# A change to a kernel

A Trainium2 kernel in raw Bass. Each change is traced through the code before it is run; then its result is given, and at the end why.

## The inputs

The reference program's inputs, by name, type and shape:

~~~text
L0_attn_hidden_states: float32 [1, 2048, 128]
L0_attn_Wq: float32 [128, 128]
L0_attn_bq: float32 [128]
L0_attn_Wk: float32 [128, 128]
L0_attn_bk: float32 [128]
L0_attn_Wv: float32 [128, 128]
L0_attn_bv: float32 [128]
L0_ffn_Wg: float32 [8, 128, 128]
L0_ffn_Wu: float32 [8, 128, 128]
L0_ffn_Wd: float32 [8, 128, 128]
L0_ffn_Wr: float32 [128, 8]
L0_ffn_temperature: float32 [1]
L0_c: float32 [1, 128]
L0_wmod: float32 [128, 768]
~~~

## The kernel

This version passes the check below. Parts that the changes do not touch are left out, as marked.

~~~python
from contextlib import ExitStack
import numpy as np
import concourse.bass as bass
from concourse import mybir
F32 = mybir.dt.float32
BF16 = mybir.dt.bfloat16
ACT = mybir.ActivationFunctionType
ALU = mybir.AluOpType
AX_X = mybir.AxisListType.X
P = 128
D = 128
S = 2048
H = 16
HD = D // H
NT = S // P
BANK = 512
NB = S // BANK
TPB = BANK // P
E = 8
EI = 128
EPS = 1e-5
SCALE = 1.0 / float(np.sqrt(np.float32(HD)))
SPLITS = 3
BLOCK = HD * SPLITS
# ... lines 25 to 35 stand in the diff
    return k - RING if k >= RING else {0: -2, 1: -1, 2: -3}[k]
def adaln_block(nc, x, wq, bq, wk, bk, wv, bv, wg, wu, wd, wr, temp, c, wmod, cos_t, sin_t, ident, tri, out):
    with ExitStack() as ctx:
        def sb(name, shape, dt=F32):
            return ctx.enter_context(nc.sbuf_tensor(name, shape, dt))
        def sem(name):
            return ctx.enter_context(nc.semaphore(name))
        split_dram = nc.dram_tensor("qk_split_scratch", [2, D, SPLITS, S], BF16).ap()
# ... lines 44 to 50 stand in the diff
        ones_row = sb("ones_row", [1, P])
        wmod_sb = sb("wmod_sb", [P, 6 * D])
        cs = sb("cs", [P, 8])
        silu_b = sb("silu_b", [P, P])
        mod = sb("mod", [P, 6])
        gate_raw = sb("gate_raw", [P, 2, D])
        gate_sgn = sb("gate_sgn", [P, 2, D])
        gate_abs = sb("gate_abs", [P, 2, D])
        gate = sb("gate", [P, 2, D])
        wg_sb = sb("wg_sb", [P, E, EI])
        wu_sb = sb("wu_sb", [P, E, EI])
        wd_sb = sb("wd_sb", [P, E, D])
        wr_sb = sb("wr_sb", [P, E])
        temp_sb = sb("temp_sb", [P, 2])
        tri_sb = sb("tri_sb", [P, E, E])
        stats = sb("stats", [P, NT, 6])
        mv = sb("mv", [P, NT, 2])
        var_e = sb("var_e", [P, NT])
        mhalf = sb("mhalf", [P, NT])
        rstd = sb("rstd", [P, NT])
        z_sb = sb("z_sb", [P, NT, D])
        hT = sb("hT", [P, S])
        v_sb = sb("v_sb", [P, NT, D])
        parts = sb("parts", [P, 2, SPLITS, S], BF16)
# ... lines 75 to 80 left out
        m_part = sb("m_part", [P, 2, NT, NB])
# ... lines 82 to 85 left out
        cx = sb("cx", [P, BANK])
        rsum = sb("rsum", [P, TPB, NB])
        ctx_sb = sb("ctx_sb", [P, NT, D])
        cos_sb, sin_sb = probs[:, 0, :], probs[:, 1, :]
        qk_f = probs[:, 2, :]
        qk_t = probs[:, 3, :]
        rt = sb("rt", [P, 14, NT * E])
        cmp = sb("cmp", [P, 2, NT * E * E])
        rs2 = sb("rs2", [P, 8, NT])
        sg = [probs[:, 0, i * BANK:(i + 1) * BANK] for i in range(2)]
# ... lines 96 to 102 stand in the diff
        mod_in = sem("mod_in")
        t_in = sem("t_in")
        f_in = sem("f_in")
# ... lines 106 to 113 stand in the diff
        zT = sem("zT")
        hT_ok = sem("hT_ok")
        w_rot = sem("w_rot")
        col_mm = sem("col_mm")
# ... lines 118 to 124 stand in the diff
        rope = sem("rope")
        part1 = sem("part1")
        rest1 = sem("rest1")
        part2 = sem("part2")
        part3 = sem("part3")
# ... lines 130 to 135 stand in the diff
        m_full = sem("m_full")
        m_done = sem("m_done")
        pv_done = sem("pv_done")
        m_ready = sem("m_ready")
        mT_mm = sem("mT_mm")
        mT_ok = sem("mT_ok")
        cx_ok = sem("cx_ok")
# ... lines 143 to 149 stand in the diff
        zT2 = sem("zT2")
        hT2_ok = sem("hT2_ok")
        log_mm = sem("log_mm")
        sig_in = sem("sig_in")
# ... lines 154 to 160 stand in the diff
        down_mm = sem("down_mm")
        comb_ok = sem("comb_ok")
        y_ok = sem("y_ok")
# ... lines 164 to 168 left out
        def operand_rows(sp, dst_q, dst_k, b, h, done):
            h8 = h * HD
            qs = split_dram[0, bass.ds(h8, HD)] if not isinstance(h, int) else split_dram[0, h8:h8 + HD]
            ks = split_dram[1, bass.ds(h8, HD)] if not isinstance(h, int) else split_dram[1, h8:h8 + HD]
            for i in range(SPLITS):
                rows = slice(i * BLOCK, (i + 1) * BLOCK)
                sp.dma_start(dst_q[rows, b, :],
                             qs[:, i:i + 1, :].broadcast_to([HD, SPLITS, S])).then_inc(done, 16)
                sp.dma_start(dst_k[rows, b, :], ks.rearrange("d j n -> (d j) n")).then_inc(done, 16)
        SET = 2 * SPLITS * 16
        @block.sync
# ... lines 180 to 186 stand in the diff
            sp.dma_start(wu_sb[:], wu.rearrange("e d i -> d e i")).then_inc(f_in, 16)
            sp.dma_start(wd_sb[:], wd.rearrange("e i d -> i e d")).then_inc(f_in, 16)
# ... lines 189 to 200 stand in the diff
            operand_rows(sp, e_q, e_k, 0, 0, sete[0])
            def shift_rows(h, b):
                sp.wait_ge(mT_ok, h + 1)
                sp.dma_start(e_q[SHIFT_ROW:SHIFT_ROW + SPLITS, b, :].rearrange("i (t p) -> i t p", p=P),
                             mT[:]).then_inc(shift[b], 16)
            shift_rows(0, 0)
            def pair(p, first=False, last=False):
                if not last:
                    sp.wait_ge(m_done, (2 * p + 1) * NT * NB)
                    operand_rows(sp, m_q, m_k, 0, 2 * p + 2, setm[0])
                if not first:
                    sp.wait_ge(pv_done, 2 * p * NT)
                operand_rows(sp, e_q, e_k, 1, 2 * p + 1, sete[1])
                shift_rows(2 * p + 1, 1)
                if not last:
                    sp.wait_ge(m_done, (2 * p + 2) * NT * NB)
                    operand_rows(sp, m_q, m_k, 1, 2 * p + 3, setm[1])
                    sp.wait_ge(pv_done, (2 * p + 1) * NT)
                    operand_rows(sp, e_q, e_k, 0, 2 * p + 2, sete[0])
                    shift_rows(2 * p + 2, 0)
            pair(0, first=True)
            with sp.Fori(1, H // 2 - 1) as p:
                pair(p)
            pair(H // 2 - 1, last=True)
            sp.wait_ge(out_ok, NB)
            for i in range(NB):
                t = slice(i * TPB, (i + 1) * TPB)
                sp.dma_start(out[0].rearrange("(t p) d -> p t d", p=P)[:, t, :], o_sb[:, t, :]).then_inc(y_ok, 16)
            sp.wait_ge(y_ok, 16 * NB)
        @block.gpsimd
# ... lines 231 to 239 stand in the diff
                    (m_split[:], 0.0), (v_head[:], 0.0), (v_head[:, :, :, HD:HD + 1], 1.0)]
# ... lines 241 to 247 stand in the diff
                    if not first:
                        pool.wait_ge(pv_done, (h - 1) * NT)
                    src = v_sb[:, :, h * HD:(h + 1) * HD] if isinstance(h, int) else v_sb[:, :, bass.ds(h * HD, HD)]
                    nc.gpsimd.tensor_copy(v_head[:, b, :, 0:HD], src).then_inc(vh_ok, 1)
            pair(0, first=True)
# ... lines 253 to 289 stand in the diff
            act.wait_ge(part3, 2 * NB)
            shift_copy(0)
# ... lines 292 to 298 stand in the diff
                        act.wait_ge(shift[1 - b], 16 * (p + 1))
                        nc.scalar.copy(mT[:], ps[0:SPLITS * NT, AUX, 0:P // 2].bitcast(BF16)).then_inc(mT_ok, 1)
                    if not first or k >= PSLOTS:
                        act.wait_ge(pv_done, step - PSLOTS + 1)
                    for j in range(NB):
                        q = 4 * k + j
                        act.wait_ge(s_full, p * PAIR * NB + q + 1)
                        nc.scalar.activation(probs[:, k % PSLOTS, j * BANK:(j + 1) * BANK],
                                             ps[:, EB + q % RING, :], ACT.Exp, scale=SCALE).then_inc(p_done, 1)
                    if k % NT == 0 and not (first and k == 0):
# ... lines 309 to 312 left out
                        nc.scalar.copy(cx[:], ps[:, ACC, :]).then_inc(cx_ok, 1)
            pair(0, first=True)
            with act.Fori(1, H // 2 - 1) as p:
                pair(p)
            pair(H // 2 - 1, last=True)
# ... lines 318 to 337 stand in the diff
            def link(ins):
                count[0] += 1
# ... lines 340 to 415 stand in the diff
                if not first:
                    dve.wait_ge(mT_mm, h)
                chain(nc.vector.tensor_reduce(m_neg[:], m_part[:, b], AX_X, ALU.max, negate=True), h, 0)
                chain(nc.vector.tensor_copy(m_split[:, 0:NT], m_neg[:]), h, 1)
                chain(nc.vector.tensor_tensor(m_rest[:], m_neg[:], m_split[:, 0:NT], ALU.subtract), h, 2)
                chain(nc.vector.tensor_copy(m_split[:, NT:2 * NT], m_rest[:]), h, 3)
                nc.vector.tensor_tensor(m_split[:, 2 * NT:3 * NT], m_rest[:], m_split[:, NT:2 * NT],
                                        ALU.subtract).then_inc(m_ready, 1)
# ... lines 424 to 445 stand in the diff
                        normalise(2 * p + k // NT - 1)
            pair(0, first=True)
            with dve.Fori(1, H // 2 - 1) as p:
                pair(p)
            pair(H // 2 - 1, last=True)
# ... lines 451 to 477 stand in the diff
            link(nc.vector.reciprocal(rt[:, 3], rt[:, 2]))
            lower = float(0.5 - np.log(4.0 / 3.0))
            center = float(1.0 / np.e)
            link(nc.vector.tensor_scalar(rt[:, 0], rt[:, 3], -center, None, ALU.add))
            link(nc.vector.tensor_scalar(rt[:, 1], rt[:, 0], -1.0, None, ALU.mult))
            nc.vector.tensor_tensor(rt[:, 4], rt[:, 0], rt[:, 1], ALU.max).then_inc(wexp_in, 1)
            link(nc.vector.tensor_scalar(rt[:, 7], rt[:, 3], lower, None, ALU.is_ge))
            link(nc.vector.tensor_scalar(rt[:, 8], rt[:, 3], 0.5, None, ALU.is_le))
            link(nc.vector.tensor_tensor(rt[:, 7], rt[:, 7], rt[:, 8], ALU.mult))
            dve.wait_ge(wexp, 2)
            link(nc.vector.tensor_tensor(rt[:, 9], rt[:, 5], rt[:, 7], ALU.mult))
            link(nc.vector.tensor_reduce(rs2[:, 0], te(9), AX_X, ALU.add))
            link(nc.vector.tensor_scalar(rs2[:, 1], rs2[:, 0], 1e-8, None, ALU.is_lt))
            link(nc.vector.tensor_scalar(rs2[:, 2], rs2[:, 1], -1.0, 1.0, ALU.mult, ALU.add))
            mine = te(6).unsqueeze(3).broadcast_to([P, NT, E, E])
            other = te(6).unsqueeze(2).broadcast_to([P, NT, E, E])
            cm = [cmp[:, i].rearrange("p (t a b) -> p t a b", a=E, b=E) for i in range(2)]
            link(nc.vector.tensor_tensor(cm[0], other, mine, ALU.is_gt))
            link(nc.vector.tensor_tensor(cm[1], other, mine, ALU.is_equal))
            link(nc.vector.tensor_tensor(cm[1], cm[1], tri_sb[:].unsqueeze(1).broadcast_to([P, NT, E, E]), ALU.mult))
            link(nc.vector.tensor_tensor(cmp[:, 0], cmp[:, 0], cmp[:, 1], ALU.add))
            link(nc.vector.tensor_reduce(rt[:, 10], cmp[:, 0].rearrange("p (t b) -> p t b", b=E), AX_X, ALU.add))
            link(nc.vector.tensor_scalar(rt[:, 11], rt[:, 10], 2.0, None, ALU.is_lt))
            link(nc.vector.tensor_tensor(rt[:, 11], rt[:, 11], rt[:, 6], ALU.mult))
            link(nc.vector.tensor_reduce(rs2[:, 3], te(11), AX_X, ALU.add))
            link(nc.vector.tensor_scalar(rs2[:, 3], rs2[:, 3], 1e-8, None, ALU.max))
            link(nc.vector.reciprocal(rs2[:, 4], rs2[:, 3]))
            link(nc.vector.tensor_tensor(te(11), te(11), wide(rs2[:, 4]), ALU.mult))
            link(nc.vector.tensor_tensor(te(11), te(11), wide(rs2[:, 1]), ALU.mult))
            link(nc.vector.tensor_tensor(te(9), te(9), wide(rs2[:, 2]), ALU.mult))
            link(nc.vector.tensor_tensor(rt[:, 9], rt[:, 9], rt[:, 11], ALU.add))
            link(nc.vector.tensor_reduce(rs2[:, 5], te(9), AX_X, ALU.add))
            link(nc.vector.tensor_scalar(rs2[:, 5], rs2[:, 5], 1e-8, None, ALU.max))
            link(nc.vector.reciprocal(rs2[:, 6], rs2[:, 5]))
            link(nc.vector.tensor_tensor(te(12), te(9), wide(rs2[:, 6]), ALU.mult))
            def combine(n):
                dve.wait_ge(down_mm, n + 1)
                if n >= 1:
                    dve.wait_ge(comb_ok, TPB * n)
                e, tb = n % E, n // E
                for c in range(TPB):
                    t = tb * TPB + c
                    src = ps[:, 4 + n % 2, c * D:(c + 1) * D]
                    wt = te(12)[:, t, e:e + 1]
                    if e == 0:
                        last = nc.vector.tensor_scalar(y_sb[:, t, :], src, wt, None, ALU.mult)
                    else:
                        last = nc.vector.scalar_tensor_tensor(y_sb[:, t, :], src, wt, y_sb[:, t, :], ALU.mult, ALU.add)
                    last.then_inc(comb_ok, 1)
                if e == E - 1:
                    dve.wait_ge(comb_ok, TPB * (n + 1))
                    t = slice(tb * TPB, (tb + 1) * TPB)
# ... lines 530 to 542 stand in the diff
            mm = nc.tensor.matmul
            pe.wait_ge(id_in, 16)
# ... lines 545 to 583 stand in the diff
                mm(ps[:, MB + n % RING, :], m_q[0:SCORE_ROWS, b, k * P:(k + 1) * P],
                   m_k[0:SCORE_ROWS, b, j * BANK:(j + 1) * BANK], start=True, stop=True).then_inc(m_full, 1)
            def shift_transpose(h, read=True):
# ... lines 587 to 589 left out
                nc.tensor.transpose(ps[:, AUX, 0:P // 2].bitcast(BF16), m_split[:], id_b[:]).then_inc(mT_mm, 1)
            def sums_transpose(h):
                pe.wait_ge(cx_ok, h + 1)
                pe.wait_ge(mT_ok, h + 2)
                for c in range(TPB):
                    last = nc.tensor.transpose(ps[:, AUX, c * P:(c + 1) * P], cx[:, c * P:(c + 1) * P], id_f[:])
                last.then_inc(cxT, 1)
# ... lines 597 to 610 stand in the diff
                kt = k % NT
                pe.wait_ge(p_done, (step + 1) * NB)
                for j in range(NB):
                    last = mm(ps[32 * j:32 * j + 32, ACC, :], v_head[:, b, kt, :],
                              probs[:, k % PSLOTS, j * BANK:(j + 1) * BANK], start=(kt == 0), stop=(kt == NT - 1))
                last.then_inc(pv_done, 1)
            def pair(p, first=False, last=False):
                for k in range(PAIR):
                    m = k + PRO
# ... lines 620 to 623 left out
                    do_max = not last or m < PAIR
                    if do_max and m % NT == 0:
                        pe.wait_ge(setm[(m // NT) % 2], SET * (p + m // PAIR + 1))
                    for j in range(NB):
                        q = NB * k + j
                        if not first or q >= RING:
                            pe.wait_ge(p_done, p * PAIR * NB + previous(q) + 1)
                        mm(ps[:, EB + q % RING, :], e_k[:, b, (k % NT) * P:(k % NT + 1) * P],
                           e_q[:, b, j * BANK:(j + 1) * BANK], start=True, stop=True).then_inc(s_full, 1)
                        if do_max:
                            score((m // NT) % 2, m % NT, j, q, (p * PAIR + PRO) * NB + previous(q) + 1)
                    if k == 0:
                        if not first:
                            values(p * PAIR - 1, PAIR - 1)
                    else:
                        if (k - 1) % NT == 0:
                            pe.wait_ge(vh_ok, 2 * p + b + 1)
                            if not first or b == 1:
                                pe.wait_ge(cx_ok, 2 * p + b)
# ... lines 643 to 649 stand in the diff
                pair(p)
            pair(H // 2 - 1, last=True)
            values(H * NT - 1, PAIR - 1)
            pe.wait_ge(cx_ok, H)
            pe.wait_ge(ctx_ok, H - 1)
# ... lines 655 to 669 stand in the diff
                    pe.wait_ge(comb_ok, TPB * (n - 1))
                for cc in range(TPB):
# ... lines 672 to 685 stand in the diff
def tables():
    pos = np.arange(S, dtype=np.float32)
    inv = np.power(10000.0, -2.0 * np.arange(HD // 2) / HD).astype(np.float32)
# ... lines 689 to 691 left out
    before = np.tril(np.ones((E, E), np.float32), -1)
    return {"cos": cos_t, "sin": sin_t, "ident": np.eye(P, dtype=np.float32),
            "tri": np.broadcast_to(before, (P, E, E)).copy()}
def kernel(**inputs):
# ... lines 696 to 702 left out
    args.append(nc.dram_tensor("out_0_dram", (1, S, D), F32, kind="ExternalOutput").ap())
# ... lines 704 to 706 left out
~~~

## The check

Each version is built for the chip and then run in the instruction-level simulator with its race detector on. The run must end, and the outputs must be finite and agree with the reference within bounds. A version can fail by a data race, a semaphore race, a deadlock, NaN or inf, wrong values, a read of memory that it has not written, or a refusal by the build. The simulator fills memory that was never written with NaN and refuses most reads of bytes that still belong to an earlier tile.

## Change 1, to the kernel above

~~~diff
--- before.py
+++ after.py
@@ -25,11 +25,12 @@
 ROWS = BLOCK * SPLITS
 SHIFT_ROW = 96
 SCORE_ROWS = SHIFT_ROW
-LEAD = 4
+LEAD = 3
 PRO = NT + LEAD
 PAIR = 2 * NT
 EB, MB, ACC, AUX = 0, 3, 6, 7
 RING = 3
+OFF = (PAIR - PRO) * 4 % RING
 PSLOTS = 4
 MOPS = 4
 def previous(k):
@@ -44,7 +45,8 @@
         ps = ctx.enter_context(nc.psum_tensor("ps", [P, 8, BANK], F32))
         x_sb = sb("x_sb", [P, NT, D])
         w_sb = sb("w_sb", [P, 5, D])
-        b_row = sb("b_row", [1, 5, D])
+        b_row = sb("b_row", [1, 4, D])
+        bv_all = sb("bv_all", [P, D])
         b_col = sb("b_col", [P, 4])
         id_f = sb("id_f", [P, P])
         id_b = sb("id_b", [P, P], BF16)
@@ -96,7 +98,7 @@
         hh = [probs[:, 1, i * BANK:(i + 1) * BANK] for i in range(2)]
         y_sb = probs[:, 2, :].rearrange("p (t d) -> p t d", d=D)
         o_sb = probs[:, 3, :].rearrange("p (t d) -> p t d", d=D)
-        x_in = sem("x_in")
+        x_in = [sem(f"x_in{n}") for n in range(NB)]
         w_in = sem("w_in")
         b_in = sem("b_in")
         c_in = sem("c_in")
@@ -106,8 +108,8 @@
         id_in = sem("id_in")
         ones = sem("ones")
         dch = sem("dch")
-        ach = sem("ach")
-        pch = sem("pch")
+        id_ok = sem("id_ok")
+        rsum_ok = sem("rsum_ok")
         stat_ok = sem("stat_ok")
         rstd_ok = sem("rstd_ok")
         z_ok = sem("z_ok")
@@ -118,7 +120,6 @@
         col_ok = sem("col_ok")
         mod_mm = sem("mod_mm")
         mod_ok = sem("mod_ok")
-        gate_mm = sem("gate_mm")
         silu_ok = sem("silu_ok")
         e1 = sem("e1")
         proj = sem("proj")
@@ -130,6 +131,8 @@
         split_out = sem("split_out")
         vproj = sem("vproj")
         v_ok = sem("v_ok")
+        bv_in = sem("bv_in")
+        vb_ok = sem("vb_ok")
         pad_ok = sem("pad_ok")
         s_full = sem("s_full")
         p_done = sem("p_done")
@@ -143,7 +146,6 @@
         cxT = sem("cxT")
         ctx_ok = sem("ctx_ok")
         vh_ok = sem("vh_ok")
-        x1_ok = sem("x1_ok")
         stat2_ok = sem("stat2_ok")
         rstd2_ok = sem("rstd2_ok")
         z2_ok = sem("z2_ok")
@@ -154,7 +156,6 @@
         sig_e = sem("sig_e")
         wexp_in = sem("wexp_in")
         wexp = sem("wexp")
-        route_ok = sem("route_ok")
         gu_mm = sem("gu_mm")
         silu_done = sem("silu_done")
         h_ok = sem("h_ok")
@@ -180,7 +181,7 @@
         def _(sp):
             for i in range(4):
                 t = slice(i * TPB, (i + 1) * TPB)
-                sp.dma_start(x_sb[:, t, :], x[0].rearrange("(t p) d -> p t d", p=P)[:, t, :]).then_inc(x_in, 16)
+                sp.dma_start(x_sb[:, t, :], x[0].rearrange("(t p) d -> p t d", p=P)[:, t, :]).then_inc(x_in[i], 16)
             sp.dma_start(cos_sb, cos_t).then_inc(t_in, 16)
             sp.dma_start(sin_sb, sin_t).then_inc(t_in, 16)
             sp.dma_start(wg_sb[:], wg.rearrange("e d i -> d e i")).then_inc(f_in, 16)
@@ -189,12 +190,13 @@
             sp.dma_start(wr_sb[:], wr).then_inc(f_in, 16)
             sp.dma_start(temp_sb[:, 0:1], temp.rearrange("(a b) -> a b", a=1).broadcast_to([P, 1])).then_inc(f_in, 16)
             sp.dma_start(tri_sb[:], tri).then_inc(f_in, 16)
-            for qk in range(2):
-                sp.wait_ge(part3, NB * (qk + 1))
-                sp.wait_ge(part2, NB * (qk + 1))
-                sp.wait_ge(part1, NB * (qk + 1))
-                sp.dma_start(split_dram[qk], parts[:, qk]).then_inc(split_out, 16)
-            sp.wait_ge(split_out, 32)
+            for i in range(2 * NB):
+                qk, col = i // NB, slice((i % NB) * BANK, (i % NB + 1) * BANK)
+                sp.wait_ge(part1, i + 1)
+                sp.wait_ge(part2, i + 1)
+                sp.wait_ge(part3, i + 1)
+                sp.dma_start(split_dram[qk, :, :, col], parts[:, qk, :, col]).then_inc(split_out, 16)
+            sp.wait_ge(split_out, 16 * 2 * NB)
             sp.wait_ge(pad_ok, 9)
             operand_rows(sp, m_q, m_k, 0, 0, setm[0])
             operand_rows(sp, m_q, m_k, 1, 1, setm[1])
@@ -231,9 +233,11 @@
         def _(pool):
             nc.gpsimd.memset(mhalf[:], -0.5).then_inc(pad_ok, 1)
             pool.wait_ge(pad_ok, 1)
-            pool.wait_ge(stat_ok, 1)
-            nc.gpsimd.tensor_tensor(rstd[:], var_e[:], mhalf[:], ALU.pow).then_inc(rstd_ok, 1)
-            pool.wait_ge(rstd_ok, 1)
+            for n in range(NB):
+                t = slice(n * TPB, (n + 1) * TPB)
+                pool.wait_ge(stat_ok, n + 1)
+                nc.gpsimd.tensor_tensor(rstd[:, t], var_e[:, t], mhalf[:, t], ALU.pow).then_inc(rstd_ok, 1)
+                pool.wait_ge(rstd_ok, n + 1)
             pads = [(m_q[64:96, :, :].bitcast(F32), 0.0), (m_k[64:96, :, :].bitcast(F32), 0.0),
                     (e_q[64:128, :, :].bitcast(F32), 0.0), (e_k[64:128, :, :].bitcast(F32), 0.0),
                     (e_k[SHIFT_ROW:SHIFT_ROW + SPLITS, :, :], 1.0),
@@ -241,7 +245,18 @@
             for n, (buf, value) in enumerate(pads):
                 nc.gpsimd.memset(buf, value).then_inc(pad_ok, 1)
                 pool.wait_ge(pad_ok, n + 2)
-            pool.wait_ge(v_ok, NB)
+            for i in range(2 * NB):
+                qk, col = i // NB, slice((i % NB) * BANK, (i % NB + 1) * BANK)
+                pool.wait_ge(part2, i + 1)
+                nc.gpsimd.tensor_tensor(parts[:, qk, 2, col], qk_t[:, col], parts[:, qk, 1, col],
+                                        ALU.subtract).then_inc(part3, 1)
+            pool.wait_ge(bv_in, 16)
+            for n in range(NB):
+                t = slice(n * TPB, (n + 1) * TPB)
+                pool.wait_ge(v_ok, n + 1)
+                nc.gpsimd.tensor_tensor(v_sb[:, t, :], v_sb[:, t, :],
+                                        bv_all[:].unsqueeze(1).broadcast_to([P, TPB, D]), ALU.add).then_inc(vb_ok, 1)
+            pool.wait_ge(vb_ok, NB)
             def pair(p, first=False, last=False):
                 for b in range(2):
                     h = 2 * p + b
@@ -253,37 +268,48 @@
             with pool.Fori(1, H // 2 - 1) as p:
                 pair(p)
             pair(H // 2 - 1, last=True)
-            pool.wait_ge(stat2_ok, 1)
-            nc.gpsimd.tensor_tensor(rstd[:], var_e[:], mhalf[:], ALU.pow).then_inc(rstd2_ok, 1)
+            for n in range(NB):
+                t = slice(n * TPB, (n + 1) * TPB)
+                pool.wait_ge(stat2_ok, n + 1)
+                nc.gpsimd.tensor_tensor(rstd[:, t], var_e[:, t], mhalf[:, t], ALU.pow).then_inc(rstd2_ok, 1)
         @block.scalar
         def _(act):
             act.dma_start(cs[:, 0:1], c.rearrange("a d -> d a")).then_inc(c_in, 16)
+            for i, b in ((0, bq), (2, bk)):
+                act.dma_start(b_row[0:1, i, :], b.rearrange("(a d) -> a d", a=1)).then_inc(b_in, 16)
+            for i, w in ((0, wq), (2, wk)):
+                act.dma_start(w_sb[:, i, :], w).then_inc(w_in, 16)
+            act.dma_start(id_f[:], ident).then_inc(id_in, 16)
             act.dma_start(wmod_sb[:], wmod).then_inc(mod_in, 16)
-            act.dma_start(id_f[:], ident).then_inc(id_in, 16)
-            for i, w in ((0, wq), (2, wk), (4, wv)):
-                act.dma_start(w_sb[:, i, :], w).then_inc(w_in, 16)
-            for i, b in ((0, bq), (2, bk), (4, bv)):
-                act.dma_start(b_row[0:1, i, :], b.rearrange("(a d) -> a d", a=1)).then_inc(b_in, 16)
+            act.dma_start(w_sb[:, 4, :], wv).then_inc(w_in, 16)
+            act.dma_start(bv_all[:], bv.rearrange("(a d) -> a d", a=1).broadcast_to([P, D])).then_inc(bv_in, 16)
             act.wait_ge(c_in, 16)
             nc.scalar.activation(cs[:, 1:2], cs[:, 0:1], ACT.Exp, scale=-1.0).then_inc(e1, 1)
             act.wait_ge(id_in, 16)
-            nc.scalar.copy(id_b[:], id_f[:]).then_inc(ach, 1)
+            nc.scalar.copy(id_b[:], id_f[:]).then_inc(id_ok, 1)
             act.wait_ge(mod_ok, 1)
             for n in range(NB):
                 act.wait_ge(zT, n + 1)
                 nc.scalar.activation(hT[:, n * BANK:(n + 1) * BANK], ps[:, n, :], ACT.Identity,
                                      bias=mod[:, 0:1], scale=mod[:, 1:2]).then_inc(hT_ok, 1)
-            for n in range(NB):
+            def values_copy(n):
                 act.wait_ge(vproj, n + 1)
                 nc.scalar.copy(v_sb[:, n * TPB:(n + 1) * TPB, :],
-                               ps[:, 4 + n, :].rearrange("p (t d) -> p t d", d=D)).then_inc(v_ok, 1)
-            for qk in range(2):
-                for n in range(NB):
-                    col = slice(n * BANK, (n + 1) * BANK)
-                    act.wait_ge(rope, qk * NB + n + 1)
-                    nc.scalar.copy(parts[:, qk, 0, col], qk_f[:, col]).then_inc(part1, 1)
-                    act.wait_ge(rest1, qk * NB + n + 1)
-                    nc.scalar.copy(parts[:, qk, 1, col], qk_t[:, col]).then_inc(part2, 1)
+                               ps[:, 4 + n % 2, :].rearrange("p (t d) -> p t d", d=D)).then_inc(v_ok, 1)
+            def second_part(i):
+                qk, col = i // NB, slice((i % NB) * BANK, (i % NB + 1) * BANK)
+                act.wait_ge(rest1, i + 1)
+                nc.scalar.copy(parts[:, qk, 1, col], qk_t[:, col]).then_inc(part2, 1)
+            for i in range(2 * NB):
+                qk, col = i // NB, slice((i % NB) * BANK, (i % NB + 1) * BANK)
+                act.wait_ge(rope, i + 1)
+                nc.scalar.copy(parts[:, qk, 0, col], qk_f[:, col]).then_inc(part1, 1)
+                if i >= 1:
+                    second_part(i - 1)
+                if i % 2 == 0 and i >= 2:
+                    values_copy(i // 2 - 1)
+            second_part(2 * NB - 1)
+            values_copy(NB - 1)
             def shift_copy(h):
                 act.wait_ge(mT_mm, h + 1)
                 nc.scalar.copy(mT[:], ps[0:SPLITS * NT, AUX, 0:P // 2].bitcast(BF16)).then_inc(mT_ok, 1)
@@ -292,7 +318,7 @@
             def pair(p, first=False, last=False):
                 for k in range(PAIR):
                     step = p * PAIR + k
-                    if k in (PAIR // 2 - 2, PAIR - 2) and not (last and k > NT):
+                    if k % NT == NT - 1 and not (last and k > NT):
                         b = 1 if k < NT else 0
                         h = 2 * p + (1 if k < NT else 2)
                         act.wait_ge(mT_mm, h + 1)
@@ -318,20 +344,28 @@
             act.wait_ge(pv_done, H * NT)
             act.wait_ge(cxT, H - 1)
             nc.scalar.copy(cx[:], ps[:, ACC, :]).then_inc(cx_ok, 1)
-            for n in range(NB):
+            def second_norm(n):
                 act.wait_ge(zT2, n + 1)
-                nc.scalar.activation(hT[:, n * BANK:(n + 1) * BANK], ps[:, n, :], ACT.Identity,
+                nc.scalar.activation(hT[:, n * BANK:(n + 1) * BANK], ps[:, ACC + n % 2, :], ACT.Identity,
                                      bias=mod[:, 3:4], scale=mod[:, 4:5]).then_inc(hT2_ok, 1)
+            def silu(n):
+                act.wait_ge(gu_mm, n + 1)
+                if n >= 2:
+                    act.wait_ge(h_ok, n - 1)
+                nc.scalar.activation(sg[n % 2], ps[:, 2 * (n % 2), :], ACT.Silu).then_inc(silu_done, 1)
+            second_norm(0)
+            silu(0)
+            second_norm(1)
+            silu(1)
+            second_norm(2)
+            second_norm(3)
             act.wait_ge(sig_in, 1)
             nc.scalar.activation(rt[:, 1], rt[:, 0], ACT.Exp).then_inc(sig_e, 1)
             act.wait_ge(wexp_in, 1)
             nc.scalar.activation(rt[:, 5], rt[:, 4], ACT.Exp, scale=-1.0 / 0.1).then_inc(wexp, 1)
             nc.scalar.activation(rt[:, 6], rt[:, 4], ACT.Exp, scale=-1.0 / 0.3).then_inc(wexp, 1)
-            for n in range(NB * E):
-                act.wait_ge(gu_mm, n + 1)
-                if n >= 2:
-                    act.wait_ge(h_ok, n - 1)
-                nc.scalar.activation(sg[n % 2], ps[:, 2 * (n % 2), :], ACT.Silu).then_inc(silu_done, 1)
+            for n in range(2, NB * E):
+                silu(n)
         @block.vector
         def _(dve):
             count = [0]
@@ -340,76 +374,84 @@
                 ins.then_inc(dch, 1)
                 dve.wait_ge(dch, count[0])
             nc.vector.memset(ones_row[:], 1.0).then_inc(ones, 1)
+            def statistics(n, done):
+                for t in range(n * TPB, (n + 1) * TPB):
+                    ins = nc.vector.bn_stats(stats[:, t, :], x_sb[:, t, :])
+                link(ins)
+                for t in range(n * TPB, (n + 1) * TPB):
+                    ins = nc.vector.bn_aggr(mv[:, t, :], stats[:, t, :])
+                link(ins)
+                t = slice(n * TPB, (n + 1) * TPB)
+                nc.vector.tensor_scalar(var_e[:, t], mv[:, t, 1], EPS, None, ALU.add).then_inc(done, 1)
+            def standard(n, done):
+                for t in range(n * TPB, (n + 1) * TPB):
+                    nc.vector.tensor_scalar(z_sb[:, t, :], x_sb[:, t, :], mv[:, t, 0:1], rstd[:, t:t + 1],
+                                            ALU.subtract, ALU.mult).then_inc(done, 1)
             for n in range(NB):
-                dve.wait_ge(x_in, 16 * NB)
-                for t in range(n * TPB, (n + 1) * TPB):
-                    last = nc.vector.bn_stats(stats[:, t, :], x_sb[:, t, :])
-            link(last)
-            for t in range(NT):
-                last = nc.vector.bn_aggr(mv[:, t, :], stats[:, t, :])
-            link(last)
-            nc.vector.tensor_scalar(var_e[:], mv[:, :, 1], EPS, None, ALU.add).then_inc(stat_ok, 1)
+                dve.wait_ge(x_in[n], 16)
+                statistics(n, stat_ok)
             dve.wait_ge(e1, 1)
             link(nc.vector.tensor_scalar(cs[:, 2:3], cs[:, 1:2], 1.0, None, ALU.add))
             link(nc.vector.reciprocal(cs[:, 3:4], cs[:, 2:3]))
             link(nc.vector.tensor_tensor(cs[:, 4:5], cs[:, 0:1], cs[:, 3:4], ALU.mult))
             nc.vector.tensor_copy(silu_b[:], cs[:, 4:5].broadcast_to([P, P])).then_inc(silu_ok, 1)
             dve.wait_ge(w_in, 48)
-            dve.wait_ge(b_in, 48)
+            dve.wait_ge(b_in, 32)
             for i in (0, 2):
                 for src, dst in ((w_sb[:, i, :], w_sb[:, i + 1, :]), (b_row[0:1, i, :], b_row[0:1, i + 1, :])):
                     sv = src.rearrange("p (m e) -> p m e", e=2)
                     dv = dst.rearrange("p (m e) -> p m e", e=2)
                     nc.vector.tensor_scalar(dv[:, :, 0], sv[:, :, 1], -1.0, None, ALU.mult).then_inc(w_rot, 1)
                     nc.vector.tensor_copy(dv[:, :, 1], sv[:, :, 0]).then_inc(w_rot, 1)
-            dve.wait_ge(rstd_ok, 1)
-            for t in range(NT):
-                nc.vector.tensor_scalar(z_sb[:, t, :], x_sb[:, t, :], mv[:, t, 0:1], rstd[:, t:t + 1],
-                                        ALU.subtract, ALU.mult).then_inc(z_ok, 1)
-            dve.wait_ge(mod_mm, 1)
-            link(nc.vector.tensor_copy(mod[:], ps[:, 7, 0:6]))
-            nc.vector.tensor_scalar(mod[:].rearrange("p (a b) -> p a b", b=3)[:, :, 1],
-                                    mod[:].rearrange("p (a b) -> p a b", b=3)[:, :, 1], 1.0, None,
-                                    ALU.add).then_inc(mod_ok, 1)
-            dve.wait_ge(gate_mm, 1)
-            link(nc.vector.tensor_copy(gate_raw[:], ps[:, 6, 0:2 * D].rearrange("p (a d) -> p a d", a=2)))
+            for n in range(NB):
+                dve.wait_ge(rstd_ok, n + 1)
+                standard(n, z_ok)
+                if n == 0:
+                    dve.wait_ge(mod_mm, 1)
+                    link(nc.vector.tensor_copy(mod[:], ps[:, 7, 2 * D:2 * D + 6]))
+                    scales = mod[:].rearrange("p (a b) -> p a b", b=3)[:, :, 1]
+                    nc.vector.tensor_scalar(scales, scales, 1.0, None, ALU.add).then_inc(mod_ok, 1)
             dve.wait_ge(col_mm, 1)
-            nc.vector.tensor_copy(b_col[:], ps[:, 5, 0:4]).then_inc(col_ok, 1)
+            nc.vector.tensor_copy(b_col[:], ps[:, 6, 0:4]).then_inc(col_ok, 1)
+            dve.wait_ge(col_ok, 1)
+            def first_rest(i):
+                qk, col = i // NB, slice((i % NB) * BANK, (i % NB + 1) * BANK)
+                dve.wait_ge(part1, i + 1)
+                nc.vector.tensor_tensor(qk_t[:, col], qk_f[:, col], parts[:, qk, 0, col],
+                                        ALU.subtract).then_inc(rest1, 1)
+            dve.wait_ge(t_in, 32)
+            for i in range(2 * NB):
+                qk, n = i // NB, i % NB
+                col = slice(n * BANK, (n + 1) * BANK)
+                bank = 2 * (i % 2)
+                dve.wait_ge(proj, i + 1)
+                if i >= NB:
+                    dve.wait_ge(part2, i - NB + 1)
+                    dve.wait_ge(part3, i - NB + 1)
+                nc.vector.scalar_tensor_tensor(qk_f[:, col], ps[:, bank, :], b_col[:, 2 * qk:2 * qk + 1],
+                                               cos_sb[:, col], ALU.add, ALU.mult).then_inc(dch, 1)
+                count[0] += 1
+                link(nc.vector.scalar_tensor_tensor(qk_t[:, col], ps[:, bank + 1, :], b_col[:, 2 * qk + 1:2 * qk + 2],
+                                                    sin_sb[:, col], ALU.add, ALU.mult))
+                nc.vector.tensor_tensor(qk_f[:, col], qk_f[:, col], qk_t[:, col], ALU.add).then_inc(rope, 1)
+                if i >= 1:
+                    first_rest(i - 1)
+            first_rest(2 * NB - 1)
+            link(nc.vector.tensor_copy(gate_raw[:], ps[:, 7, 0:2 * D].rearrange("p (a d) -> p a d", a=2)))
             link(nc.vector.tensor_scalar(gate_abs[:], gate_raw[:], -1.0, None, ALU.mult))
             link(nc.vector.tensor_tensor(gate_abs[:], gate_abs[:], gate_raw[:], ALU.max))
             link(nc.vector.tensor_scalar(gate_abs[:], gate_abs[:], 0.25, None, ALU.max))
             link(nc.vector.tensor_scalar(gate_sgn[:], gate_raw[:], 0.0, 2.0, ALU.is_ge, ALU.mult))
             link(nc.vector.tensor_scalar(gate_sgn[:], gate_sgn[:], -1.0, None, ALU.add))
             link(nc.vector.tensor_tensor(gate[:], gate_sgn[:], gate_abs[:], ALU.mult))
-            dve.wait_ge(col_ok, 1)
-            dve.wait_ge(t_in, 32)
-            for qk in range(2):
-                for n in range(NB):
-                    i = qk * NB + n
-                    col = slice(n * BANK, (n + 1) * BANK)
-                    dve.wait_ge(proj, i + 1)
-                    bank = 2 * (i % 2)
-                    if i >= NB:
-                        dve.wait_ge(part2, i - NB + 1)
-                    link(nc.vector.scalar_tensor_tensor(qk_f[:, col], ps[:, bank, :], b_col[:, 2 * qk:2 * qk + 1],
-                                                        cos_sb[:, col], ALU.add, ALU.mult))
-                    link(nc.vector.scalar_tensor_tensor(qk_t[:, col], ps[:, bank + 1, :], b_col[:, 2 * qk + 1:2 * qk + 2],
-                                                        sin_sb[:, col], ALU.add, ALU.mult))
-                    nc.vector.tensor_tensor(qk_f[:, col], qk_f[:, col], qk_t[:, col], ALU.add).then_inc(rope, 1)
-                    dve.wait_ge(part1, i + 1)
-                    nc.vector.tensor_tensor(qk_t[:, col], qk_f[:, col], parts[:, qk, 0, col],
-                                            ALU.subtract).then_inc(rest1, 1)
-                    dve.wait_ge(part2, i + 1)
-                    nc.vector.tensor_tensor(parts[:, qk, 2, col], qk_t[:, col], parts[:, qk, 1, col],
-                                            ALU.subtract).then_inc(part3, 1)
             base = count[0]
             def chain(ins, h, n):
                 ins.then_inc(dch, 1)
                 dve.wait_ge(dch, base + h * MOPS + n + 1)
-            def max_step(m, b, k, before=0):
+            def max_step(m, b, k, before):
                 for j in range(NB):
                     dve.wait_ge(m_full, m * NB + j + 1)
-                    nc.vector.tensor_reduce(m_part[:, b, k % NT, j:j + 1], ps[:, MB + (NB * before + j) % RING, :],
+                    nc.vector.tensor_reduce(m_part[:, b, k % NT, j:j + 1], ps[:, MB + (before + j) % RING, :],
                                             AX_X, ALU.max).then_inc(m_done, 1)
             def max_head(h, b, first=False):
                 dve.wait_ge(m_done, (h + 1) * NT * NB)
@@ -424,22 +466,22 @@
             def normalise(h):
                 dve.wait_ge(cxT, h + 1)
                 aux = ps[:, AUX, :].rearrange("p (c j r) -> p c j r", c=TPB, r=32)
-                nc.vector.reciprocal(rsum[:], aux[:, :, :, HD]).then_inc(pch, 1)
-                dve.wait_ge(pch, h + 1)
+                nc.vector.reciprocal(rsum[:], aux[:, :, :, HD]).then_inc(rsum_ok, 1)
+                dve.wait_ge(rsum_ok, h + 1)
                 dst = ctx_sb[:, :, h * HD:(h + 1) * HD] if isinstance(h, int) else ctx_sb[:, :, bass.ds(h * HD, HD)]
                 nc.vector.tensor_tensor(dst.rearrange("p (j c) d -> p c j d", c=TPB), aux[:, :, :, 0:HD],
                                         rsum[:].unsqueeze(3).broadcast_to([P, TPB, NB, HD]),
                                         ALU.mult).then_inc(ctx_ok, 1)
             dve.wait_ge(pad_ok, 9)
             for m in range(PRO):
-                max_step(m, m // NT, m, m)
+                max_step(m, m // NT, m, NB * m + OFF)
                 if m == NT - 1:
                     max_head(0, 0, first=True)
             def pair(p, first=False, last=False):
                 for k in range(PAIR):
                     m = k + PRO
                     if not last or m < PAIR:
-                        max_step(p * PAIR + m, (m // NT) % 2, m, k)
+                        max_step(p * PAIR + m, (m // NT) % 2, m, NB * k)
                         if m % NT == NT - 1:
                             max_head(2 * p + m // NT, (m // NT) % 2)
                     if k % NT == 2 and not (first and k == 2):
@@ -451,27 +493,32 @@
             normalise(H - 1)
             count[0] = base + H * MOPS
             dve.wait_ge(ctx_ok, H)
-            link(nc.vector.tensor_tensor(ctx_sb[:], ctx_sb[:], gate[:, 0:1, :].broadcast_to([P, NT, D]), ALU.mult))
-            link(nc.vector.tensor_tensor(x_sb[:], x_sb[:], ctx_sb[:], ALU.add))
-            for t in range(NT):
-                last = nc.vector.bn_stats(stats[:, t, :], x_sb[:, t, :])
-            link(last)
-            for t in range(NT):
-                last = nc.vector.bn_aggr(mv[:, t, :], stats[:, t, :])
-            link(last)
-            nc.vector.tensor_scalar(var_e[:], mv[:, :, 1], EPS, None, ALU.add).then_inc(stat2_ok, 1)
+            for n in range(NB):
+                t = slice(n * TPB, (n + 1) * TPB)
+                link(nc.vector.tensor_tensor(ctx_sb[:, t], ctx_sb[:, t], gate[:, 0:1, :].broadcast_to([P, TPB, D]),
+                                             ALU.mult))
+                link(nc.vector.tensor_tensor(x_sb[:, t], x_sb[:, t], ctx_sb[:, t], ALU.add))
+                statistics(n, stat2_ok)
+                if n >= 1:
+                    dve.wait_ge(rstd2_ok, n)
+                    standard(n - 1, z2_ok)
+            dve.wait_ge(rstd2_ok, NB)
+            standard(NB - 1, z2_ok)
+            def hidden(n):
+                dve.wait_ge(silu_done, n + 1)
+                if n >= 2:
+                    dve.wait_ge(down_mm, n - 1)
+                nc.vector.tensor_tensor(hh[n % 2], sg[n % 2], ps[:, 2 * (n % 2) + 1, :], ALU.mult).then_inc(h_ok, 1)
+            hidden(0)
+            hidden(1)
             dve.wait_ge(f_in, 96)
             link(nc.vector.reciprocal(temp_sb[:, 1:2], temp_sb[:, 0:1]))
-            dve.wait_ge(rstd2_ok, 1)
-            for t in range(NT):
-                nc.vector.tensor_scalar(z_sb[:, t, :], x_sb[:, t, :], mv[:, t, 0:1], rstd[:, t:t + 1],
-                                        ALU.subtract, ALU.mult).then_inc(z2_ok, 1)
             def te(i):
                 return rt[:, i].rearrange("p (t e) -> p t e", e=E)
             def wide(a):
                 return a.unsqueeze(2).broadcast_to([P, NT, E])
             dve.wait_ge(log_mm, 1)
-            nc.vector.tensor_scalar(rt[:, 0], ps[:, 7, 0:NT * E], temp_sb[:, 1:2], -1.0, ALU.mult,
+            nc.vector.tensor_scalar(rt[:, 0], ps[:, ACC, 0:NT * E], temp_sb[:, 1:2], -1.0, ALU.mult,
                                     ALU.mult).then_inc(sig_in, 1)
             dve.wait_ge(sig_e, 1)
             link(nc.vector.tensor_scalar(rt[:, 2], rt[:, 1], 1.0, None, ALU.add))
@@ -530,13 +577,10 @@
                     link(nc.vector.tensor_tensor(y_sb[:, t, :], y_sb[:, t, :],
                                                  gate[:, 1:2, :].broadcast_to([P, TPB, D]), ALU.mult))
                     nc.vector.tensor_tensor(o_sb[:, t, :], x_sb[:, t, :], y_sb[:, t, :], ALU.add).then_inc(out_ok, 1)
-            for n in range(NB * E):
-                dve.wait_ge(silu_done, n + 1)
-                if n >= 2:
-                    dve.wait_ge(down_mm, n - 1)
-                nc.vector.tensor_tensor(hh[n % 2], sg[n % 2], ps[:, 2 * (n % 2) + 1, :], ALU.mult).then_inc(h_ok, 1)
-                if n >= 1:
-                    combine(n - 1)
+            combine(0)
+            for n in range(2, NB * E):
+                hidden(n)
+                combine(n - 1)
             combine(NB * E - 1)
         @block.tensor
         def _(pe):
@@ -545,39 +589,39 @@
             pe.wait_ge(silu_ok, 1)
             pe.wait_ge(mod_in, 16)
             for i in range(6):
-                last = mm(ps[:, 7, i:i + 1], wmod_sb[:, i * D:(i + 1) * D], cs[:, 4:5], start=True, stop=True)
+                mm(ps[:, 7, 2 * D + i:2 * D + i + 1], wmod_sb[:, i * D:(i + 1) * D], cs[:, 4:5], start=True, stop=True)
+            for i, g in enumerate((2, 5)):
+                last = mm(ps[:, 7, i * D:(i + 1) * D], silu_b[:], wmod_sb[:, g * D:(g + 1) * D], start=True, stop=True)
             last.then_inc(mod_mm, 1)
-            for i, g in enumerate((2, 5)):
-                last = mm(ps[:, 6, i * D:(i + 1) * D], silu_b[:], wmod_sb[:, g * D:(g + 1) * D], start=True, stop=True)
-            last.then_inc(gate_mm, 1)
-            pe.wait_ge(w_rot, 8)
-            pe.wait_ge(ones, 1)
-            for i in range(4):
-                last = mm(ps[:, 5, i:i + 1], b_row[0:1, i, :], ones_row[0:1, 0:1], start=True, stop=True)
-            last.then_inc(col_mm, 1)
             for n in range(NB):
                 pe.wait_ge(z_ok, (n + 1) * TPB)
                 for c in range(TPB):
                     last = nc.tensor.transpose(ps[:, n, c * P:(c + 1) * P], z_sb[:, n * TPB + c, :], id_f[:])
                 last.then_inc(zT, 1)
-            pe.wait_ge(col_ok, 1)
-            pe.wait_ge(dch, 6)
-            for n in range(NB):
-                pe.wait_ge(hT_ok, n + 1)
+            pe.wait_ge(w_rot, 8)
+            pe.wait_ge(ones, 1)
+            for i in range(4):
+                last = mm(ps[:, 6, i:i + 1], b_row[0:1, i, :], ones_row[0:1, 0:1], start=True, stop=True)
+            last.then_inc(col_mm, 1)
+            def project_values(n):
+                if n >= 2:
+                    pe.wait_ge(v_ok, n - 1)
                 for c in range(TPB):
                     t = n * TPB + c
-                    dst = ps[:, 4 + n, c * D:(c + 1) * D]
-                    mm(dst, hT[:, t * P:(t + 1) * P], w_sb[:, 4, :], start=True, stop=False)
-                    last = mm(dst, ones_row[:], b_row[0:1, 4, :], start=False, stop=True)
+                    last = mm(ps[:, 4 + n % 2, c * D:(c + 1) * D], hT[:, t * P:(t + 1) * P], w_sb[:, 4, :],
+                              start=True, stop=True)
                 last.then_inc(vproj, 1)
             for i in range(2 * NB):
                 qk, n = i // NB, i % NB
+                pe.wait_ge(hT_ok, min(2 * i + 2, NB))
                 if i >= 2:
                     pe.wait_ge(rope, i - 1)
                 for r in range(2):
                     last = mm(ps[:, 2 * (i % 2) + r, :], w_sb[:, 2 * qk + r, :], hT[:, n * BANK:(n + 1) * BANK],
                               start=True, stop=True)
                 last.then_inc(proj, 1)
+                if i % 2 == 1:
+                    project_values(i // 2)
             def score(b, k, j, n, prev):
                 if prev is not None:
                     pe.wait_ge(m_done, prev)
@@ -597,14 +641,14 @@
             pe.wait_ge(pad_ok, 9)
             pe.wait_ge(v_ok, NB)
             pe.wait_ge(rope, 2 * NB)
-            pe.wait_ge(ach, 1)
+            pe.wait_ge(id_ok, 1)
             for m in range(PRO):
                 if m % NT == 0:
                     pe.wait_ge(setm[m // NT], SET)
                 for j in range(NB):
                     n = NB * m + j
-                    score(m // NT, m % NT, j, n, n - RING + 1 if n >= RING else None)
-                if m == NT + 2:
+                    score(m // NT, m % NT, j, n + OFF, n - RING + 1 if n >= RING else None)
+                if m == NT:
                     shift_transpose(0, read=False)
             def values(step, k):
                 b = (k // NT) % 2
@@ -643,7 +687,7 @@
                         values(p * PAIR + k - 1, k - 1)
                     if k % NT == 2 and not (first and k == 2):
                         sums_transpose(2 * p + b - 1)
-                    if k % NT == NT - 3 and not (last and b == 1):
+                    if k % NT == NT - 2 and not (last and b == 1):
                         shift_transpose(2 * p + b + 1, read=not first or b == 1)
             pair(0, first=True)
             with pe.Fori(1, H // 2 - 1) as p:
@@ -655,15 +699,20 @@
             for cc in range(TPB):
                 lastmm = nc.tensor.transpose(ps[:, AUX, cc * P:(cc + 1) * P], cx[:, cc * P:(cc + 1) * P], id_f[:])
             lastmm.then_inc(cxT, 1)
-            for n in range(NB):
+            def second_transpose(n):
                 pe.wait_ge(z2_ok, (n + 1) * TPB)
+                if n >= 2:
+                    pe.wait_ge(hT2_ok, n - 1)
                 for cc in range(TPB):
-                    lastmm = nc.tensor.transpose(ps[:, n, cc * P:(cc + 1) * P], z_sb[:, n * TPB + cc, :], id_f[:])
+                    lastmm = nc.tensor.transpose(ps[:, ACC + n % 2, cc * P:(cc + 1) * P], z_sb[:, n * TPB + cc, :], id_f[:])
                 lastmm.then_inc(zT2, 1)
-            pe.wait_ge(hT2_ok, NB)
-            for t in range(NT):
-                lastmm = mm(ps[:, 7, t * E:(t + 1) * E], hT[:, t * P:(t + 1) * P], wr_sb[:], start=True, stop=True)
-            lastmm.then_inc(log_mm, 1)
+            def gate_up(n):
+                e, col = n % E, slice((n // E) * BANK, (n // E + 1) * BANK)
+                pe.wait_ge(hT2_ok, n // E + 1)
+                if n >= 2:
+                    pe.wait_ge(h_ok, n - 1)
+                mm(ps[:, 2 * (n % 2), :], wg_sb[:, e, :], hT[:, col], start=True, stop=True)
+                mm(ps[:, 2 * (n % 2) + 1, :], wu_sb[:, e, :], hT[:, col], start=True, stop=True).then_inc(gu_mm, 1)
             def down(n):
                 pe.wait_ge(h_ok, n + 1)
                 if n >= 2:
@@ -672,14 +721,21 @@
                     lastmm = mm(ps[:, 4 + n % 2, cc * D:(cc + 1) * D], hh[n % 2][:, cc * P:(cc + 1) * P],
                                 wd_sb[:, n % E, :], start=True, stop=True)
                 lastmm.then_inc(down_mm, 1)
-            for n in range(NB * E):
-                e, col = n % E, slice((n // E) * BANK, (n // E + 1) * BANK)
-                if n >= 2:
-                    pe.wait_ge(h_ok, n - 1)
-                mm(ps[:, 2 * (n % 2), :], wg_sb[:, e, :], hT[:, col], start=True, stop=True)
-                mm(ps[:, 2 * (n % 2) + 1, :], wu_sb[:, e, :], hT[:, col], start=True, stop=True).then_inc(gu_mm, 1)
-                if n >= 1:
-                    down(n - 1)
+            pe.wait_ge(f_in, 96)
+            second_transpose(0)
+            gate_up(0)
+            second_transpose(1)
+            gate_up(1)
+            second_transpose(2)
+            second_transpose(3)
+            pe.wait_ge(hT2_ok, NB)
+            for t in range(NT):
+                lastmm = mm(ps[:, ACC, t * E:(t + 1) * E], hT[:, t * P:(t + 1) * P], wr_sb[:], start=True, stop=True)
+            lastmm.then_inc(log_mm, 1)
+            down(0)
+            for n in range(2, NB * E):
+                gate_up(n)
+                down(n - 1)
             down(NB * E - 1)
 _INS = ["L0_attn_hidden_states", "L0_attn_Wq", "L0_attn_bq", "L0_attn_Wk", "L0_attn_bk", "L0_attn_Wv", "L0_attn_bv",
         "L0_ffn_Wg", "L0_ffn_Wu", "L0_ffn_Wd", "L0_ffn_Wr", "L0_ffn_temperature", "L0_c", "L0_wmod"]
~~~

### Trace

1. The diff, in order.
 - Constants: `LEAD` 4→3, so `PRO` is 19; new `OFF`.
 - Buffers: `b_row` loses a row, `bv_all` added.
 - Semaphores: `x_in` split into four; `id_ok`, `rsum_ok`, `bv_in`, `vb_ok` new; `ach`, `pch`, `gate_mm`, `x1_ok`, `route_ok` gone.
 - Sync: split stores by block.
 - Pool: `rstd` by quarters, third parts, bias add into `v_sb`.
 - Scalar: DMA order, `values_copy` on banks 4/5, delayed second parts, `mT` copy at k=15/31, second norm from banks 6/7, silu 0 and 1 early.
 - Vector: quartered norms, pipelined rope, late gate, max offsets, early `hidden`.
 - Tensor: mod and gates in bank 7, columns in bank 6, interleaved projections, shift transpose moved, interleaved tail.

2. Does the score ring stay aligned? `OFF = (32-19)*4 % 3` = 52 % 3 = 1. Prologue score n uses bank 3+(n+1)%3. The last three, n=73, 74, 75, use offsets 2, 0, 1. Pair scores use q%3: q=0, 1, 2 on offsets 0, 1, 2, and `previous` gives -2, -1, -3, which are n=74, 75, 73. These match. A middle pair ends with q=125, 126, 127 on 2, 0, 1, the same. Vector reads `(before + j) % RING` with `NB*m+OFF`, then `NB*k`, the same banks. The last pair stops at k=12, m=31, global step 7*32+19+12 = 255, the last of 256.

3. Can the moved shift work hang? `max_head(2p+1)` runs at m=31, k=12; head 2p+2 at k=28. Tensor transposes at k=14 and 30, Scalar copies before its exps of k=15 and 31. Tensor's scores of k=14 need only exps through k=13 and part of 14, which Scalar issues before its wait. Sync's `shift_rows(2p+1, 1)` then feeds k=16. `setm` for heads 2p+2 and 2p+3 is needed at k=13 and k=29; Sync queues the first before that shift and the second after `mT_ok` from k=15. `sums_transpose` at k=18 waits `mT_ok, h + 2`, met at k=15. The `mT` overwrite still waits `shift[1-b]` at 16(p+1). In the prologue, after m=16 `shift_transpose(0)` needs `max_head(0)` from m=15. Its first lines are left out but unchanged. No cycle is visible.

4. First norm. `stat_ok` reaches n+1 per quarter; Pool writes `rstd[:, t]`, and Vector waits `rstd_ok, n + 1`. `mod` is read in trip 0 after `mod_mm`, whose increment sits on the last of all eight bank 7 matmuls; the Trainium skill's TensorE page says matmuls complete in program order. Tensor's transposes follow that increment, so `mod_mm` does not depend on `z_ok`. Do the gates survive in bank 7 until their late copy? The next writer is `shift_transpose(0)`, whose operand `m_split` comes from `max_head(0)`, itself after the linked copy on Vector. The unseen wait there is unchanged, and the sequence `m_ready` counts gives that order.

5. Weights: three `w_in` DMAs make 48, two `b_in` make 32. Tensor's use of `w_sb[:, 4]` comes after `w_rot` 8, reached only past `w_in` 48. `bv_all` is written by its DMA and Pool waits `bv_in` 16. Space: 512 bytes per partition removed and 512 added.

6. Projection banks. Transposes fill banks 0–3. Projection 0 writes 0 and 1 after `hT_ok` 2; projection 1 writes 2 and 3 after `hT_ok` 4; later ones wait `rope, i - 1`, after both PSUM reads. Values use banks 4, 5: n=2 after `v_ok` 1, n=3 after `v_ok` 2. Scalar copies value 0 at i=2 and value 1 at i=4. Tensor blocks at i=5 for `v_ok` 1; Scalar needs `rope` 3, from projection 2, already issued. At i=7 it needs `v_ok` 2; Scalar's i=4 needs `rope` 5, from projection 4. Both resolve.

7. Is `qk_t` overwritten while Pool reads it? At i=4, Vector waits `part2` 1 and `part3` 1 first; at i=7, 4 and 4. `part3` comes from Pool after `part2`, so readers of that column are finished. `first_rest(i-1)` waits `part1`, which follows the `rope` add, covering the same-engine read. Scalar's second part i-1 comes after `part1` i, and Vector's `first_rest(i-1)` needs only `part1` i, where the counts are one-based: already given in the earlier trip. Pool's pads precede the third parts but wait only on Pool's own counts. Scalar's `part3, 2 * NB` wait closes probability slot 3 before any exp.

8. Split stores: eight DMAs, each after all three parts; `split_out` 128 is the complete sum. Pool adds the bias after each `v_ok`, and `vb_ok` 4 precedes the `v_head` copies. All Pool operands are in SBUF, which the Trainium skill's PSUM page requires of that engine. The opcodes and broadcast strides are ordinary elementwise forms.

9. Chain counts. Two rope multiplies raise `dch` by two and `count` by two before the wait. `base` is taken after the gate links, and the tail resets to `base + H * MOPS`. The removed Tensor wait on `dch` 6 protected the old bank 7 and 6 reuse by values, now gone. The removed `col_ok` wait on Tensor loses nothing: bank 6 is next written by `values`, after `m_done` counts that follow the column copy on Vector.

10. Second norm. `second_transpose` 0 writes bank 6 after `cx_ok, H`; 1 writes bank 7 after `z2_ok`, which follows Vector's `ctx_ok, H`. Trips 2 and 3 wait `hT2_ok` 1 and 2. Logits go to bank 6 after `hT2_ok` 4, so norm 2 has read it. `mv` and `rstd` columns are quarter-disjoint, with `rstd2_ok, n` before quarter n-1 is read.

11. Tail handshake. `gate_up(0)` and `(1)` use banks 0–3, columns 0:512, after `hT2_ok` 1 and `f_in` 96 (six DMAs). Scalar runs norm 0, silu 0, norm 1, silu 1, norms 2 and 3; Tensor supplies transpose 0, gate 0, transpose 1, gate 1, transposes 2 and 3 in matching order. Could Vector stall it? All `z2_ok` precede `hidden(0)`. `hidden(1)` needs silu 1 only, then logits arrive. `sg` and `hh` overlay `probs`; Scalar passed `pv_done, H * NT` before silu 0, and Vector follows `silu_done`.

12. Steady tail: `down(0)` needs `h_ok` 1; `gate_up(2)` `h_ok` 1; `down(1)` `h_ok` 2. Vector combines 0, then `hidden(2)` needs `silu_done` 3 and `down_mm` 1. `down(2)` needs `h_ok` 3 and `comb_ok` 4. The last: `hidden(31)`, `combine(30)`, `combine(31)`, with `down(31)` after `h_ok` 32. Every wait has an earlier source.

13. No fault followed through. The riskiest new access is Pool's read of `qk_t` against Vector's rewrite four blocks later, closed by `dve.wait_ge(part3, i - NB + 1)`; the ring shift is closed by `OFF` = 1. The forecast is a pass, with residual doubt on the left-out lines.

Verdict before the run: it passes the check (chance of passing: 86 in 100).

### Result

The version passed the check.

## Why change 1 passed

A near version failed with a data race:

~~~text
PsumBankConflict: PSUM bank conflict (core 0): PE WRITE(ps) and the earlier DVE READ(ps) both use PSUM bank 3, partitions 0-31, and nothing orders them: the earlier instruction is DVE instruction #188 and engine PE is only synchronized with DVE instructions through #187.
Prior Instruction I-2130 : DVE TensorReduce wait:S[m_full]>=76 out=[dt.float32@m_part_set+75:[[128, 128], [1, 1]]] in=[dt.float32@ps_set+1536:[[4096, 128], [1, 512]]] op=AluOpType.max axis=AxisListType.X  update:S[m_done]++1
[cut]
~~~

From that version to this one:

~~~diff
--- before.py
+++ after.py
@@ -31,4 +31,5 @@
 EB, MB, ACC, AUX = 0, 3, 6, 7
 RING = 3
+OFF = (PAIR - PRO) * 4 % RING
 PSLOTS = 4
 MOPS = 4
@@ -448,8 +449,8 @@
                 ins.then_inc(dch, 1)
                 dve.wait_ge(dch, base + h * MOPS + n + 1)
-            def max_step(m, b, k, before=0):
+            def max_step(m, b, k, before):
                 for j in range(NB):
                     dve.wait_ge(m_full, m * NB + j + 1)
-                    nc.vector.tensor_reduce(m_part[:, b, k % NT, j:j + 1], ps[:, MB + (NB * before + j) % RING, :],
+                    nc.vector.tensor_reduce(m_part[:, b, k % NT, j:j + 1], ps[:, MB + (before + j) % RING, :],
                                             AX_X, ALU.max).then_inc(m_done, 1)
             def max_head(h, b, first=False):
@@ -474,5 +475,5 @@
             dve.wait_ge(pad_ok, 9)
             for m in range(PRO):
-                max_step(m, m // NT, m, m)
+                max_step(m, m // NT, m, NB * m + OFF)
                 if m == NT - 1:
                     max_head(0, 0, first=True)
@@ -481,5 +482,5 @@
                     m = k + PRO
                     if not last or m < PAIR:
-                        max_step(p * PAIR + m, (m // NT) % 2, m, k)
+                        max_step(p * PAIR + m, (m // NT) % 2, m, NB * k)
                         if m % NT == NT - 1:
                             max_head(2 * p + m // NT, (m // NT) % 2)
@@ -647,5 +648,5 @@
                 for j in range(NB):
                     n = NB * m + j
-                    score(m // NT, m % NT, j, n, n - RING + 1 if n >= RING else None)
+                    score(m // NT, m % NT, j, n + OFF, n - RING + 1 if n >= RING else None)
                 if m == NT:
                     shift_transpose(0, read=False)
~~~

With `LEAD = 3`, `PRO` is 19 and the prologue issues 76 scores, n=0 to 75. The first pair restarts its banks at `q % RING` and waits `(p * PAIR + PRO) * NB + previous(q) + 1`. For q=0 that is 76 - 2 + 1 = 75 on `m_done`, so the reduce of n=74 has finished while that of n=75 may still be running. The write is safe only if the last user of q=0's bank, 3, was n=74 or an earlier score.

`OFF = (PAIR - PRO) * 4 % RING` is 52 % 3 = 1. `score(m // NT, m % NT, j, n + OFF, ...)` then puts n=74 on 75 % 3 = 0, bank 3, and n=75 on bank 4. `max_step(m, m // NT, m, NB * m + OFF)` reads the same banks.

The near version lacks `OFF`, so n=75 sat on bank 3. Its message names a DVE `TensorReduce` with `m_full` >= 76 writing `m_part` element 75, which is n=75 (64 + 2*4 + 3), and says PE was synchronized one DVE instruction short. The PE write is likely the first pair's q=0 score.

The old `LEAD = 4` gave 80 scores and an offset of 48 % 3 = 0, so it needed no shift. The rule, that something must order a PE write and a DVE read of one bank and the same partitions, comes from the message and the PSUM page.

On a chip. No chip run of this version is shown, and a pass in the simulator leaves that open.

The trace in hindsight. The forecast was right, and step 2 decided it: offsets 2, 0, 1 for n=73 to 75 against `previous` recount correctly. Step 13 ranks Pool's `qk_t` read as riskiest, yet also names `OFF`.

Step 9 is false in "The removed Tensor wait on `dch` 6 protected the old bank 7 and 6 reuse". The old links ran two for statistics, three for `cs`, then the `mod` copy as sixth, so 6 covered bank 7. The gate copy from bank 6 was seventh; the removed `col_ok` wait covered it, because Vector waited for that copy before the column copy. The outcome is unaffected.

Steps 3 and 4 rested partly on the left-out start of `shift_transpose`; the pass settles those doubts for the simulator.

To carry over. When a change alters the length of a prologue that feeds a rotating set of PSUM banks, recount which bank its last writes land on against the bank that the steady loop's first wait counts assume free.
